# A change to a kernel

A Trainium2 kernel in raw Bass. Each change is traced through the code before it is run; then its result is given, and at the end why.

## The inputs

The reference program's inputs, by name, type and shape:

~~~text
x: float32 [6250, 64]
src: int32 [200000]
dst: int32 [200000]
edge_attr_64: float32 [200000, 64]
edge_weight1: float32 [200000, 1]
L0_gnn_Wa: float32 [64, 64]
L0_gnn_att_w: float32 [128, 1]
L0_gnn_Wg: float32 [64, 64]
L0_gnn_gate_w: float32 [192, 1]
L1_gnn_eng: float32 [64]
L1_gnn_enb: float32 [64]
L1_gnn_eW1: float32 [64, 256]
L1_gnn_eb1: float32 [256]
L1_gnn_eW2: float32 [256, 64]
L1_gnn_eb2: float32 [64]
L1_gnn_Wq: float32 [3, 64, 64]
L1_gnn_bq: float32 [3, 64]
L1_gnn_Wkn: float32 [3, 64, 64]
L1_gnn_bkn: float32 [3, 64]
L1_gnn_Wke: float32 [3, 64, 64]
L1_gnn_bke: float32 [3, 64]
L1_gnn_Wvn: float32 [3, 64, 64]
L1_gnn_bvn: float32 [3, 64]
L1_gnn_Wve: float32 [3, 64, 64]
L1_gnn_bve: float32 [3, 64]
L1_gnn_Wself: float32 [3, 64, 64]
L1_gnn_bself: float32 [3, 64]
L1_gnn_Wih: float32 [3, 64, 64]
L1_gnn_bih: float32 [3, 64]
L1_gnn_Whh: float32 [3, 64, 64]
L1_gnn_bhh: float32 [3, 64]
L1_gnn_Wout: float32 [3, 64, 64]
L1_gnn_bout: float32 [3, 64]
L1_gnn_n1g: float32 [3, 64]
L1_gnn_n1b: float32 [3, 64]
L1_gnn_n2g: float32 [3, 64]
L1_gnn_n2b: float32 [3, 64]
L1_gnn_mW1: float32 [3, 64, 256]
L1_gnn_mb1: float32 [3, 256]
L1_gnn_mW2: float32 [3, 256, 64]
L1_gnn_mb2: float32 [3, 64]
L1_gnn_ng: float32 [64]
L1_gnn_nb: float32 [64]
~~~

## The kernel

This version passes the check below. Parts that the changes do not touch are left out, as marked.

~~~python
import concourse.bass as bass
from concourse import mybir
from contextlib import ExitStack
P = 128
N = 6250
E = 200000
D = 64
H = 8
HD = D // H
L = 3
HID = 4 * D
C = 56
NCH = 28
CT = 40
T = C * NCH
EP = P * T
NT = 49
NPR = (NT + 1) // 2
NP = 2 * NPR * P
NW = NPR * P
# ... lines 21 to 30 left out
R1 = 2 * H + D
# ... lines 32 to 50 left out
BSELF, BIH, BHH, BOUT, MB2, N1G, N1B, N2G, N2B, NGC, NBC = range(11)
# ... lines 52 to 57 left out
def build(nc, A, out):
# ... lines 59 to 70 left out
    st1 = dram("st1", (EP + 1 + P, R1))
# ... lines 72 to 80 left out
    with ctx:
# ... lines 82 to 86 left out
        ident = sb("ident", [P, P])
        onesD = sb("onesD", [P, P])
# ... lines 89 to 118 left out
        cb = sb("cb", [P, 12])
        bgc = sb("bgc", [P, 1])
        bkv = sb("bkv", [P, 2, D])
        PS = ctx.enter_context(nc.psum_tensor("PS", [P, 8, 512], f32))
# ... lines 123 to 163 left out
        prep_dve, prep_pe = sem("prep_dve"), sem("prep_pe")
# ... lines 165 to 174 left out
        done1 = sem("done1")
# ... lines 176 to 187 left out
        own_pe, turn_pe, gate_pe, out_pe, var_pe, fold_pe = (sem(n) for n in ("own_pe", "turn_pe", "gate_pe", "out_pe", "var_pe", "fold_pe"))
# ... lines 189 to 191 left out
        c_x, c_out = sem("c_x"), sem("c_out")
# ... lines 193 to 284 left out
        xn0p = S0f[:, 0:2 * NPR * D]
        xn0 = xn0p[:, 0:NT * D].rearrange("p (t d) -> p t d", t=NT)
        tp0 = S0f[:, 2 * NPR * D:(2 * NPR + NT) * D].rearrange("p (t d) -> p t d", t=NT)
        tq0 = S0f[:, (2 * NPR + NT) * D:(2 * NPR + 2 * NT) * D].rearrange("p (t d) -> p t d", t=NT)
        n49 = [S0f[:, 2 * (NPR + NT) * D + NT * k:2 * (NPR + NT) * D + NT * (k + 1)] for k in range(8)]
# ... lines 290 to 296 left out
        SXt = sb("SXt", [P, R1 * (CX + 1)])
        S1 = sb("S1", [P, C, R1])
# ... lines 299 to 302 left out
        nbT = sb("nbT", [P, P])
        Mg = sb("Mg", [P, P])
        wm = sb("wm", [P, 3])
        sd = sb("sd", [P, 2 * NPR])
        rs = sb("rs", [P, 2 * NPR])
        ss = sb("ss", [P, 2 * NPR])
# ... lines 309 to 317 left out
        SXf = SXt[:, 0:R1 * CX]
        SX = SXf.rearrange("p (r x) -> p r x", x=CX)
        SXA = SXt[:, 0:R1 * (CT + 1)].rearrange("p (r x) -> p r x", x=CT + 1)
        SXB = SXt[:, R1 * (CT + 1):R1 * (CX + 1)].rearrange("p (r x) -> p r x", x=CX - CT)
# ... lines 322 to 324 left out
        q_all = PRf[:, 0:2 * NPR * D].rearrange("p (t d) -> p t d", d=D)
        nag = PRf[:, 0:2 * NPR * D]
        rows1 = Q1f[:, 0:NT * R1].rearrange("p (t w) -> p t w", t=NT)
        rden = Q1f[:, 4000:4000 + NT * H].rearrange("p (t h) -> p t h", t=NT)
        x1n = S1[:, :, :].rearrange("p c r -> p (c r)")[:, 0:NW]
# ... lines 330 to 340 left out
        def _(sp):
# ... lines 342 to 345 left out
            loads = ((Wa_s[:, :], A["Wa"]), (Wcat[:, 0:D], A["Wa"]), (Wcat[:, D:2 * D], A["Wg"]),
                     (attc[:, 0:1], A["att_w"][0:D, :]), (attc[:, 1:2], A["att_w"][D:2 * D, :]),
                     (Wcat[:, 131:132], A["gate_w"][0:D, :]), (Wcat[:, 129:130], A["gate_w"][2 * D:3 * D, :]),
                     (gw2r[:, :], A["gate_w"][D:2 * D, :].rearrange("d o -> o d").broadcast_to([P, D])),
                     (W1raw[0:D, :], A["eW1"]), (W1raw[D:P, :], A["eW1"]),
                     (engc[0:D, :], A["eng"].unsqueeze(1)), (engc[D:P, :], A["eng"].unsqueeze(1)),
                     (enbc[:, :], A["enb"].unsqueeze(1)),
                     (eb1c[:, :], A["eb1"].rearrange("(k p) -> p k", p=P)),
                     (b2c[0:D, :], A["eb2"].unsqueeze(1)), (b2c[D:P, :], A["eb2"].unsqueeze(1)),
# ... lines 355 to 358 left out
            def col(l, j, name, s):
                for q in range(2):
                    sp.dma_start(cb[q * D:(q + 1) * D, j:j + 1], A[name][bass.ds(l, 1), :].rearrange("o d -> d o"),
# ... lines 362 to 369 left out
            def table_weights(l):
# ... lines 371 to 376 left out
                for j, name in enumerate(("bq", "bkn", "bvn", "bke", "bve")):
                    sp.dma_start(bqkv[:, j, :], A[name][bass.ds(l, 1), :].broadcast_to([P, D])).then_inc(l_t, 16)
            sp.wait_ge(p_dve, 1)
            sp.dma_start(s2exp[0:EP, :].rearrange("(p k t) o -> p k (t o)", p=P, k=4),
                         zeros[:, 0:T // 4].unsqueeze(1).broadcast_to([P, 4, T // 4])).then_inc(p_z, 16)
            sp.dma_start(st0[EP:EP + 1, :], zeros[0:1, 0:R0]).then_inc(st0_pad, 16)
            sp.dma_start(st0[EP + 1:EP + 1 + P, :], zeros[:, 0:R0]).then_inc(st0_pad, 16)
            sp.dma_start(st1[EP:EP + 1, :], zeros[0:1, 0:R1]).then_inc(st1_pad, 16)
            sp.dma_start(st1[EP + 1:EP + 2, :], zeros[0:1, 0:R1]).then_inc(ea_out, 16)
            sp.dma_start(st1[EP + 2:EP + 1 + P, :], zeros[0:P - 1, 0:R1]).then_inc(st1_pad, 16)
# ... lines 387 to 408 left out
            def loads(c, u, index):
# ... lines 410 to 417 left out
                sp.dma_start(chunk_rows(qexp, D, c).rearrange("p (k n) -> p k n", k=8),
                             zeros[:, :].unsqueeze(1).broadcast_to([P, 8, C * D // 8])).then_inc(zq, 16)
# ... lines 420 to 424 left out
            def store_fixed(st, R, o):
                hold(sp, waits_sp, f_dve, o * 5 + 5)
                sp.dma_start(st[EP + 1:EP + 1 + P, :], wfix[:, 0:R]).then_inc(f_put, 16)
            store_fixed(st0, R0, 0)
# ... lines 429 to 439 left out
                for kh in range(2):
                    mat(l, mW2s[:, kh, :], "mW2", l_w, slice(kh * P, (kh + 1) * P))
                    sp.dma_start(mb1c[:, kh:kh + 1], A["mb1"][bass.ds(l, 1), kh * P:(kh + 1) * P].rearrange("o d -> d o"),
                                 allow_slow_non_contiguous=True).then_inc(l_w, 16)
            def store_table(m, half):
                for k in half:
                    hold(sp, waits_sp, t_dve, m * NTILE + tiles_of(k)[-1] + 1)
                    c0, w = BLK[k]
                    sp.dma_start(tabkv[2 * c0:2 * (c0 + w), :].rearrange("(t p) w -> p t w", p=P),
                                 nkv[k % 2][:, 0:2 * w].rearrange("p (t w) -> p t w", w=2 * D)).then_inc(a_out[k % 2], 16)
            def store_nodes(m, x=nX):
                sp.dma_start(tabq[:, :].rearrange("(t p) d -> p t d", p=P), q_all[:, :, :]).then_inc(q_dram, 16)
                sp.dma_start(xTd[:, :], x).then_inc(h_out, 16)
            def layer(l, more):
                def sources(c, u):
                    sp.wait_ge(seen1, l * NCH + c + 1)
                    sp.dma_start(srcI[:, u, :], src_pt[:, bass.ds(c * C, C)]).then_inc(idx1[u], 16)
                def queries(c):
                    sp.wait_ge(q_flat, l * NCH + c + 1)
                    sp.dma_start(QQ[:, 0:C * D], chunk_rows(qexp, D, c)).then_inc(q_in, 16)
                def features(c, u):
                    sp.wait_ge(done1, l * NCH + c + 1)
                    sp.dma_start(EA[:, u, :, :].rearrange("p a b -> p (a b)"),
                                 eaT[bass.ds(c, 1), :, :].rearrange("o p n -> (o p) n")).then_inc(ea_in[u], 16)
                for u in range(2):
                    sources(u, u)
                hold(sp, waits_sp, n_dve, l * NB + NB)
                sp.dma_start(hTd[:, :], nH).then_inc(h_out, 16)
                hold(sp, waits_sp, h_out, (l + 1) * 32)
                for k in range(2):
                    hold(sp, waits_sp, a_out[k], (l + 1) * (16 * ((NB + 1 - k) // 2)))
                for u in range(2):
                    features(u, u)
                if more:
                    table_weights(l + 1)
                hold(sp, waits_sp, q_put, (l + 1) * (16 * NT))
                hold(sp, waits_sp, q_first, (l + 1) * 16)
                sp.dma_start(qexp[0:EP, :].rearrange("(p t) d -> p t d", p=P)[:, 0, :], qb[:, :]).then_inc(q_done, 16)
                hold(sp, waits_sp, q_done, (l + 1) * 16)
                for u in range(2):
                    queries(u)
                update_weights(l)
                with sp.Fori(1, NCH // 2) as i:
                    for u in range(2):
# ... lines 484 to 492 stand in the diff
            sp.wait_ge(u_out, 16)
            sp.wait_ge(ea_out, 16 * (NCH + 1))
            with sp.Fori(0, L - 1) as l:
                layer(l, True)
                edge_weights(l + 1)
                store_table(l + 1, range(NB))
                store_nodes(l + 1)
            layer(L - 1, False)
            for q in range(2):
                for j, name in ((NGC, "ng"), (NBC, "nb")):
                    sp.dma_start(cb[q * D:(q + 1) * D, j:j + 1], A[name].unsqueeze(1), allow_slow_non_contiguous=True).then_inc(c_x, 16)
            sp.dma_start(x1n, x1Nd[:, :]).then_inc(c_x, 16)
            for k in range(NB):
                sp.wait_ge(o_dve, nth(0, k))
                c0, w = BLK[k]
                sp.dma_start(out[2 * c0:2 * (c0 + w), :].rearrange("(t p) d -> p t d", p=P),
                             nag[:, c0:c0 + w].rearrange("p (t d) -> p t d", d=D)).then_inc(c_out, 16)
            sp.wait_ge(c_out, 16 * NB)
        @block.gpsimd
        def _(pool):
            exact = dict(allow_small_or_imprecise_dtypes=True)
            nc.gpsimd.iota(iotaR[:, :], [[1, P]], base=0, channel_multiplier=0, **exact)
            nc.gpsimd.iota(iotaC[:, :], [[1, 1]], base=0, channel_multiplier=1, **exact)
            nc.gpsimd.iota(iotaPT[:, :], [[1, 1]], base=0, channel_multiplier=T, **exact)
            nc.gpsimd.iota(iotaFX[:, :], [[1, 1]], base=EP + 1, channel_multiplier=1, **exact)
            nc.gpsimd.iota(nodeE[:, :], [[P, NT]], base=EP, channel_multiplier=1, **exact)
            nc.gpsimd.iota(nodeN[:, :], [[P, NT]], base=0, channel_multiplier=1, **exact).then_inc(pool_c, 1)
            for first, w in ((0, NT), (NT, P)):
                last = nc.gpsimd.iota(rep[:, first * NT:(first + w) * NT].rearrange("p (w c) -> p w c", c=NT),
                                      [[1, w], [0, NT]], base=0, channel_multiplier=0, **exact)
            last.then_inc(pool_c, 1)
            def gathers(u, G, tab, got, steps=range(C)):
                for t in steps:
                    nc.gpsimd.indirect_dma_start(out=G[:, u, t, :], out_offset=None, in_=tab[:, :],
                                                 in_offset=IND(ap=srcI[:, u, t:t + 1], axis=0)).then_inc(got(t), 16)
            pool.wait_ge(k_dve, 3)
            for j in range(NT):
                nc.gpsimd.indirect_dma_start(out=blocks[:, j, :], out_offset=None, in_=A["dst"].rearrange("(b k) -> b k", k=BL),
                                             in_offset=IND(ap=blockI[:, j:j + 1], axis=0)).then_inc(k_got, 16)
            pool.wait_ge(n0_tab, 16 * NG)
            pool.wait_ge(idx0[0], 16)
            gathers(0, G0, tab0, lambda t: got0[0])
            pool.wait_ge(p_rp, 16)
# ... lines 536 to 568 left out
            with pool.Fori(0, L) as l:
# ... lines 570 to 580 left out
                with pool.Fori(0, NCH // 2) as i:
                    for u in range(2):
                        c = 2 * i + u
                        pool.wait_ge(idx1[u], l * (NCH // 2 * 16) + i * 16 + 16)
                        hold(pool, waits_pool, done1, l * NCH + c + 1)
# ... lines 586 to 588 left out
                fix_and_fetch(st1, R1, l + 1, [(st1_out, (l + 1) * (16 * (NCH + 1)) + 16)], rows1)
        @block.tensor
        def _(pe):
            mm, tr = nc.tensor.matmul, nc.tensor.transpose
            pe.wait_ge(oh_ready, 2)
            ohc = oh.rearrange("p (w c) -> p c w", c=NT)
            for t in range(NT):
                last = mm(PS[0:NT, 7, 0:P], ohc[:, t, 0:NT], ohc[:, t, NT:OHW], start=(t == 0), stop=(t == NT - 1))
# ... lines 597 to 599 left out
            tr(PS[0:D, 6, 0:D], Wa_s[:, :], ident[0:D, 0:D])
            mm(PS[:, 6, 128:129], W1raw[0:D, 0:P], enbc[:, :], start=True, stop=True)
            mm(PS[:, 6, 129:130], W1raw[0:D, P:2 * P], enbc[:, :], start=True, stop=True).then_inc(p_pe, 1)
            pe.wait_ge(k_dve, 1)
            mm(PS[0:NT, 7, P:P + 1], tri[0:NT, 0:NT], cumR[0:NT, P - 1:P], start=True, stop=True).then_inc(k_pe, 1)
            pe.wait_ge(p_dve, 4)
            mm(PS[0:D, 6, 64:66], WaT[:, :], attc[:, :], start=True, stop=True).then_inc(p_pe, 1)
            pe.wait_ge(k_dve, 2)
            tr(PS[:, 7, 256:256 + NT], priorR[0:NT, :], ident[0:NT, 0:NT]).then_inc(k_pe, 1)
            pe.wait_ge(p_dve, 5)
            pe.sem_inc(n0_free, 1)
            with pe.Fori(0, NG) as g:
                hold(pe, waits_pe, n0_x, 16 * g + 16)
                for j in range(TG):
                    last = tr(PSf[0:D, 2048 + j * P:2048 + (j + 1) * P], xg[:, j, :], ident[:, :])
                last.then_inc(n0_pe, 1)
                pe.wait_ge(n0_act, 4 * g + 1)
                for j in range(TG):
                    last = mm(PSf[:, j * 256:j * 256 + 132], xTg[0:D, j * P:(j + 1) * P], Wcat[:, :], start=True, stop=True)
                last.then_inc(n0_pe, 1)
            pe.wait_ge(k_dve, 4)
            tr(PS[0:NT, 6, 0:P], firstF[:, :], ident[:, :]).then_inc(k_pe, 1)
            pe.wait_ge(k_dve, 5)
            mm(PS[0:NT, 7, 0:1], ident[0:NT, 1:NT + 1], startR[0:NT, 0:1], start=True, stop=True).then_inc(k_pe, 1)
            pe.wait_ge(n0_act, 4 * NG)
            pe.wait_ge(k_dve, 6)
            tr(PS[:, 2, 0:NT], endR[0:NT, :], ident[0:NT, 0:NT])
            tr(PS[0:V1, 4, 0:P], F1b[:, :], ident[:, :])
            tr(PS[0:V1, 5, 0:P], F2b[:, :], ident[:, :]).then_inc(k_pe, 1)
            pe.wait_ge(p_dve, PD_END)
            def turn(u, s):
                for j in range(4):
                    t = 8 * s + 2 * j
                    last = tr(PS[:, 0, j * P:(j + 1) * P], xe[:, u, t:t + 2, :].rearrange("p a d -> p (a d)"), ident[:, :])
                last.then_inc(m_pe, 1)
            def fix(V, o, maxes, fm):
                pe.wait_ge(f_dve, o * 5 + 1)
                if fm is not None:
                    tr(PS[0:D, 2, 0:P], fm, ident[:, :])
                tr(PS[0:V, 0, 0:P], MX[:, 0:V], ident[:, :])
                tr(PS[0:V, 1, 0:P], maxes, ident[:, :]).then_inc(f_pe, 1)
                pe.wait_ge(f_dve, o * 5 + 3)
                if fm is not None:
                    tr(PS[:, 5, 0:D], FMT[:, 1, :], ident[0:D, 0:D])
                tr(PS[:, 3, 0:V], sh[0:V, 0, :], ident[0:V, 0:V])
                tr(PS[:, 4, 0:V], sh[0:V, 1, :], ident[0:V, 0:V]).then_inc(f_pe, 1)
            def edges(c, u, ahead):
                pe.wait_ge(xn_ready, c + 1)
                turn(u, 0)
                for s in range(PT):
                    pe.wait_ge(m_act, 42 * c + (1 if s == 0 else 6 * s))
                    for kh in range(2):
                        for r in range(2):
                            rows = slice(r * D, (r + 1) * D)
                            last = mm(PS[:, 1 + 2 * r + kh, :], W1s[rows, kh * P:(kh + 1) * P], xT8[rows, :], start=True, stop=True)
# ... lines 655 to 657 left out
                    for kh in range(2):
                        pe.wait_ge(m_act, 42 * c + 6 * s + 3 + 2 * kh)
                        for r in range(2):
                            last = mm(PS[r * D:(r + 1) * D, 5, :], W2raw[:, kh, :], hid8[:, r, kh, :], start=(kh == 0), stop=(kh == 1))
# ... lines 662 to 671 left out
            def turn_nodes(half, banks):
                for k in half:
                    c0, w = BLK[k]
                    pe.wait_ge(u_norm, k + 1)
                    for j in range(w // P):
                        m = c0 // P + j
                        last = tr(PS[:, banks[k], j * P:(j + 1) * P], xn0p[:, m * P:(m + 1) * P], ident[:, :])
                    last.then_inc(u_turn, 1)
            def table_bias(m):
                hold(pe, waits_pe, l_t, m * (16 * NTW) + 16 * NTW)
                hold(pe, waits_pe, prep_dve, 2 * m + 1)
                return mm(PS[:, 7, 0:3 * D], nbT[0:D, :], Wqkv[0:D, 0:3 * D], start=True, stop=True)
            def update_bias(l):
                hold(pe, waits_pe, l_w, l * (16 * NLW) + 16 * NLW)
                mm(PS[:, 7, 3 * D:3 * D + 2], onesD[:, :], cb[:, BOUT:MB2 + 1], start=True, stop=True)
                for kh in range(2):
                    last = mm(PS[:, 7, 3 * D + 2 + kh:3 * D + 3 + kh], mW1s[0:D, kh * P:(kh + 1) * P], cb[0:D, N2B:N2B + 1],
                              start=True, stop=True)
                return last
            def tiles(m, some, x=nX, ready=None):
                for i in some:
# ... lines 693 to 698 left out
                    for q in range(2):
                        rows, cols = slice(q * D, (q + 1) * D), slice(3 * D * q, 3 * D * (q + 1))
                        last = mm(table_part(i, q), x[rows, c:c + P], Wqkv[rows, cols], start=True, stop=True)
                    last.then_inc(t_pe, 1)
            def spreads(m, blocks, squared=nB3, banks=SBANK):
                for k in blocks:
                    hold(pe, waits_pe, t_act, nth(m, k))
                    for i in tiles_of(k):
                        c = BLK[k][0] + TILE[i][1] * P
                        last = mm(PS[:, banks[k], 2 * i:2 * i + 2], squared[:, c:c + P], onesD[:, 0:P:D], start=True, stop=True)
                    if k in HALVES[1] or k == HALVES[0][-1]:
                        last.then_inc(s_pe, 1)
            def mean_squares(m, squared=nB3):
                hold(pe, waits_pe, t_dve, (m + 1) * NTILE)
                for k in range(NB):
                    c0, w = BLK[k]
                    mm(PS[:, k, 0:w], onesD[:, :], squared[:, c0:c0 + w], start=True, stop=True).then_inc(n_pe, 1)
            def edges1(l):
                hold(pe, waits_pe, l_e, l * (16 * NEW) + 16 * NEW)
                with pe.Fori(0, NCH // 2) as i:
                    for u in range(2):
                        n = l * NCH + 2 * i + u
                        pe.wait_ge(ea_in[u], l * (NCH // 2 * 16) + i * 16 + 16)
                        for s in range(PT):
# ... lines 723 to 725 left out
                            for j in range(4):
                                last = mm(PS[:, b + j // 2, 2 * P * (j % 2):2 * P * (j % 2) + 2 * P], EA[:, u, 4 * s + j, :], Wkvp[:, :],
                                          start=True, stop=True)
                            last.then_inc(kv_ready, 1)
                fix(V1, l + 1, lastc[:, H:R1], None)
            def own(l):
                hold(pe, waits_pe, b_x, l * 32 + 32)
                for k in range(NB):
                    c0, w = BLK[k]
                    mm(PS[:, k, 0:w], Wn[:, 0, :], nH[:, c0:c0 + w], start=True, stop=True).then_inc(own_pe, 1)
                hold(pe, waits_pe, own_act, l * NB + NB)
            def turned(l, k):
                c0, w = BLK[k]
                hold(pe, waits_pe, sums_ready, nth(l, k))
                for j in range(w // P):
                    last = tr(PS[:, k, j * P:(j + 1) * P], nag[:, c0 + j * P:c0 + (j + 1) * P], ident[:, :])
                last.then_inc(turn_pe, 1)
            def gates(l, k):
                c0, w = BLK[k]
                hold(pe, waits_pe, agg_act, nth(l, k))
                mm(PS[:, k, 0:w], Wn[:, 1, :], nB2[:, c0:c0 + w], start=True, stop=False)
                mm(PS[:, k, 0:w], Wn[:, 2, :], nH[:, c0:c0 + w], start=False, stop=True).then_inc(gate_pe, 1)
            def output(l, k):
                c0, w = BLK[k]
                hold(pe, waits_pe, mix_dve, nth(l, k))
                mm(PS[:, k, 0:w], Wn[:, 3, :], nB4[:, c0:c0 + w], start=True, stop=True).then_inc(out_pe, 1)
            def variances(l, blocks):
                for k in blocks:
                    c0, w = BLK[k]
                    hold(pe, waits_pe, sq_act, nth(l, k))
                    mm(PS[:, k, 0:w], onesD[:, :], nB3[:, c0:c0 + w], start=True, stop=True).then_inc(var_pe, 1)
            def hidden(l, h, kh):
                half = HALVES[h]
                for i, k in enumerate(half):
# ... lines 760 to 768 left out
                    for q in range(2):
                        rows = slice(q * D, (q + 1) * D)
                        last = mm(PS[:, HBANK[k][q], 0:w], mW1s[rows, kh * P:(kh + 1) * P], nB5[rows, c0:c0 + w], start=True, stop=True)
                    last.then_inc(hid_pe[kh], 1)
            def folded(l, h):
                half = HALVES[h]
                for k in half:
                    c0, w = BLK[k]
                    hold(pe, waits_pe, hid_act[1], nth(l, k if h == 0 else half[-1]))
                    for n, src in enumerate(HIDDEN):
                        kh, q = n // 2, n % 2
                        last = mm(PS[q * D:(q + 1) * D, k, 0:w], mW2s[:, kh, :], src[:, c0:c0 + w], start=(kh == 0), stop=(kh == 1))
                    last.then_inc(fold_pe, 1)
            def closing(k):
                c0, w = BLK[k]
                hold(pe, waits_pe, fold_dve, nth(L - 1, k))
                if k in HALVES[1]:
                    hold(pe, waits_pe, y_dve, HALVES[1].start)
                for j in range(w // P):
                    last = mm(PS[:, CBANK[k], j * P:(j + 1) * P], nX[:, c0 + j * P:c0 + (j + 1) * P], Mg[:, :], start=True, stop=True)
                last.then_inc(c_pe, 1)
            def first_half(l, prep):
                own(l)
                turned(l, 0)
                gates(l, 0)
                turned(l, 1)
                gates(l, 1)
                hold(pe, waits_pe, prep_dve, prep)
                output(l, 0)
                turned(l, 2)
                gates(l, 2)
                output(l, 1)
                output(l, 2)
                variances(l, HALVES[0])
                hidden(l, 0, 0)
                hidden(l, 0, 1)
                folded(l, 0)
            turn_nodes(HALVES[0], UBANK)
            spreads(0, HALVES[0], sq0)
            table_bias(0).then_inc(prep_pe, 1)
            pe.wait_ge(prep_dve, 2)
            tiles(0, range(0, 12), xT0)
            pe.wait_ge(u_copy, len(HALVES[0]))
            pe.wait_ge(s_act, 1)
            turn_nodes(HALVES[1], UBANK)
            pe.wait_ge(u_copy, HALVES[1].start + 1)
            tiles(0, range(12, 16), xT0)
            spreads(0, HALVES[1], sq0)
            pe.wait_ge(u_copy, NB)
            tiles(0, range(16, NTILE), xT0)
            mean_squares(0, sq0)
            with pe.Fori(0, L - 1) as l:
                edges1(l)
                table_bias(l + 1)
                update_bias(l).then_inc(prep_pe, 1)
                first_half(l, 2 * l + 4)
                turned(l, 3)
                turned(l, 4)
                tiles(l + 1, range(0, 4), ready=l)
                spreads(l + 1, HALVES[0])
                turned(l, 5)
                hold(pe, waits_pe, s_act, (l + 1) * (1 + len(HALVES[1])) + 1)
                turned(l, 6)
                for k in HALVES[1]:
                    gates(l, k)
                tiles(l + 1, range(4, 8), ready=l)
                for k in HALVES[1]:
                    output(l, k)
                variances(l, HALVES[1])
                tiles(l + 1, range(8, 12), ready=l)
                hidden(l, 1, 0)
                hidden(l, 1, 1)
                folded(l, 1)
                tiles(l + 1, range(12, 16), ready=l)
                spreads(l + 1, HALVES[1])
                tiles(l + 1, range(16, NTILE), ready=l)
# ... lines 845 to 858 stand in the diff
            variances(l, HALVES[1])
            for k in HALVES[0]:
                closing(k)
            hidden(l, 1, 0)
            hidden(l, 1, 1)
            folded(l, 1)
            for k in HALVES[1]:
                closing(k)
                spreads(L, [k])
        @block.scalar
        def _(act):
            f = nc.scalar.activation
            with act.Fori(0, NG) as g:
                act.wait_ge(n0_pe, 2 * g + 1)
                f(xTg[0:D, :], PSf[0:D, 2048:2048 + GN], ACT.Copy).then_inc(n0_act, 1)
                act.wait_ge(n0_free, g + 1)
                act.wait_ge(n0_pe, 2 * g + 2)
                w = PSf[:, 0:2048].rearrange("p (t w) -> p t w", w=256)
                f(tg[:, :, :], w[:, 0:TG, 0:132], ACT.Copy).then_inc(n0_act, 1)
                f(s2n[:, bass.ds(g * TG, TG)], w[:, 0:TG, 130], ACT.Copy).then_inc(n0_act, 1)
                f(xg1[:, bass.ds(g * TG, TG)], w[:, 0:TG, 131], ACT.Copy).then_inc(n0_act, 1)
            act.wait_ge(p_dve, PD_END)
            act.sem_inc(xe_free, 2)
            def features(c, k):
                act.wait_ge(m_pe, 28 * c + k)
                f(xT8[:, :], PS[:, 0, :], ACT.Copy).then_inc(m_act, 1)
            def squares(c, u):
                act.wait_ge(cen_ready, c + 1)
                f(S0r[:, :, 0:D], xe[:, u, :, :], ACT.Square).then_inc(sq_ready, 1)
            def weights(m, c0, c1):
                act.wait_ge(d0_ready, m + 1)
                f(hold8f[:, 0:8 * (c1 - c0 + 1)].rearrange("p (h x) -> p h x", x=c1 - c0 + 1),
                  dd0[:, 0, c0:c1 + 1].unsqueeze(1).broadcast_to([P, 8, c1 + 1 - c0]), ACT.Exp)
                f(gain[:, c0:c1], dd0[:, 1, c0 + 1:c1 + 1], ACT.Exp).then_inc(e0_ready, 1)
            def roots(c):
                act.wait_ge(var_ready, c + 1)
                f(sd8[:, :], rs8[:, :], ACT.Sqrt, bias=epsc[:, 0:1], scale=1.0 / D).then_inc(sqrt_ready, 1)
            def fix_exp(V, o, scale):
                act.wait_ge(f_dve, o * 5 + 2)
                f(abE[0:V, :, :], ab[0:V, :, :], ACT.Exp, scale=scale).then_inc(f_act, 1)
                act.wait_ge(f_dve, o * 5 + 4)
                f(abE[:, :, 0:V], ab[:, :, 0:V], ACT.Exp, scale=scale).then_inc(f_act, 1)
            def last_states(c):
                act.wait_ge(st0_out, 16 * c + 16)
# ... lines 903 to 984 left out
            def own(l):
                for k in range(NB):
                    c0, w = BLK[k]
                    act.wait_ge(own_pe, nth(l, k))
                    f(nB4[:, c0:c0 + w], PS[:, k, 0:w], ACT.Identity, bias=cb[:, BSELF:BSELF + 1]).then_inc(own_act, 1)
# ... lines 990 to 1043 left out
            def layer(l):
# ... lines 1045 to 1048 left out
                def edges1(c, u, ahead):
# ... lines 1050 to 1056 left out
                    if ahead:
                        query(n + 1)
                        weights(m, SX, slice(1, CX), gate8f)
                        act.wait_ge(done1, n + 3)
# ... lines 1061 to 1063 left out
                        act.dma_start(chunk_rows(st1, R1, c), S1[:, :, :].rearrange("p c w -> p (c w)")).then_inc(st1_out, 16)
                    else:
# ... lines 1066 to 1070 left out
                        act.dma_start(chunk_rows(st1, R1, c)[:, 0:CT * R1],
                                      S1[:, 0:CT, :].rearrange("p c w -> p (c w)")).then_inc(st1_out, 16)
                        weights(m + 1, SXB, slice(CT + 1, CX), gate8f[:, 0:H * (CX - CT)])
                        act.wait_ge(done1, n + 3)
                        f(S1[:, CT:C, :], SXB[:, :, 1:].rearrange("p r c -> p c r"), ACT.Copy).then_inc(s_rows, 1)
                        act.wait_ge(s_rows, n + 2)
                        act.dma_start(chunk_rows(st1, R1, c)[:, CT * R1:C * R1],
# ... lines 1078 to 1098 left out
            with act.Fori(0, L - 1) as l:
# ... lines 1100 to 1124 left out
            l = L - 1
# ... lines 1126 to 1128 left out
            for k in HALVES[0]:
                square_of_x(L, k, l)
            for k in HALVES[1]:
                gate(l, k)
            node_root(L, HALVES[0], CLOSE_SBANK)
# ... lines 1134 to 1141 left out
            square_of_x(L, 3, l)
            square_of_x(L, 4, l)
            node_root(L, [3])
            square_of_x(L, 5, l)
            square_of_x(L, 6, l)
            for k in (4, 5, 6):
                node_root(L, [k])
# ... lines 1149 to 1155 left out
        def _(dve):
            v = nc.vector
            tt, ts, stt, cp, red = v.tensor_tensor, v.tensor_scalar, v.scalar_tensor_tensor, v.tensor_copy, v.tensor_reduce
            scan = v.tensor_tensor_scan
            settle = dve.drain
            def along(ap, shape):
                return ap.unsqueeze(len(shape) - 1).broadcast_to(shape)
            v.memset(zeros[:, :], 0.0)
            v.memset(epsc[:, :], 1e-5)
            v.memset(onesD[:, :], 0.0)
# ... lines 1166 to 1170 left out
            v.memset(onesD[0:D, 0:D], 1.0 / D)
            v.memset(onesD[D:P, D:P], 1.0 / D)
            settle().then_inc(p_dve, 1)
            dve.wait_ge(pool_c, 1)
            ts(ident[:, :], iotaR[:, :], iotaC[:, 0:1], None, ALU.is_equal)
            ts(tri[:, :], iotaR[:, :], iotaC[:, 0:1], None, ALU.is_gt).then_inc(p_dve, 1)
            dve.wait_ge(d_in, 16)
            ts(hiI, sample, 7, None, ALU.logical_shift_right)
            ts(loI, sample, 127, None, ALU.bitwise_and)
# ... lines 1180 to 1184 left out
            for first, w, of in ((0, NT, hiB), (NT, P, loB)):
                cols = slice(first * NT, (first + w) * NT)
                tt(oh[:, cols].rearrange("p (w c) -> p w c", c=NT), rep[:, cols].rearrange("p (w c) -> p w c", c=NT),
                   of.unsqueeze(1).broadcast_to([P, w, NT]), ALU.is_equal).then_inc(oh_ready, 1)
# ... lines 1189 to 1192 left out
            cp(F1b[:, :], dstF[:, 0:1].broadcast_to([P, V1]))
            cp(F2b[:, :], dstF[:, T - 1:T].broadcast_to([P, V1]))
            dve.wait_ge(w_in, 16 * NWIN)
            ts(W1s[:, :], W1raw[:, :], engc[:, 0:1], None, ALU.mult)
# ... lines 1197 to 1202 left out
            tt(priorR[0:NT, :], cumR[0:NT, :], histR[0:NT, :], ALU.subtract)
# ... lines 1204 to 1209 left out
            ts(priorR[0:NT, :], priorR[0:NT, :], baseC[0:NT, 0:1], None, ALU.add)
# ... lines 1211 to 1215 left out
            ts(blockF[:, :], PS[:, 7, 256:256 + NT], -1.0, 0.0, ALU.add, ALU.max)
# ... lines 1217 to 1222 left out
            tt(below, blocksF, nodeN[:, :].unsqueeze(2).broadcast_to([P, NT, BL]), ALU.is_lt)
# ... lines 1224 to 1236 left out
            ts(lastF[:, :], PS[:, 2, 0:NT], -1.0, None, ALU.add)
            tt(degn[:, :], PS[:, 2, 0:NT], firstF[:, :], ALU.subtract)
            settle()
            ts(neF[:, :], degn[:, :], 0.0, None, ALU.is_gt)
            ts(partI[:, :], lastF[:, :], 1.0 / T, None, ALU.mult)
# ... lines 1242 to 1246 left out
            tt(partF[:, :], partF[:, :], crossF[:, :], ALU.subtract)
            settle()
            stt(crossF[:, :], partF[:, :], float(T), firstF[:, :], ALU.mult, ALU.is_gt)
            stt(partF[:, :], partF[:, :], float(EP + 1), lastF[:, :], ALU.add, ALU.subtract)
# ... lines 1251 to 1257 left out
            ts(endI[:, :], tmpN[:, :], float(EP), None, ALU.add)
            settle()
            tt(tmpN[:, :], firstF[:, :], nodeE[:, :], ALU.subtract)
# ... lines 1261 to 1277 left out
            ts(gmask[:, :], gF[0:V1, :], -1.0, BIG, ALU.add, ALU.mult)
            dve.wait_ge(rp_first, 16)
            tt(vF[:, 0:1], rpF[:, 0:1], iotaPT[:, :], ALU.is_lt)
            ts(vF[:, 1:2], iotaPT[:, :], float(T), None, ALU.add)
            tt(vF[:, 2:3], rpF[:, 1:2], iotaFX[:, :], ALU.subtract)
# ... lines 1283 to 1298 left out
            def centred(c, u, loaded):
# ... lines 1300 to 1303 left out
                ts(side, mu8[:, :], 1.0 / D, None, ALU.mult)
                settle()
                tt(X, X, along(side, [P, C, D]), ALU.subtract).then_inc(cen_ready, 1)
# ... lines 1307 to 1316 left out
            def attend(c, u, i, last=False):
# ... lines 1318 to 1334 left out
                else:
                    masks(0, CT)
                    cp(SYA[:, :, 0:1], lastc[:, :].unsqueeze(2))
# ... lines 1338 to 1351 left out
            def masks(c0, c1):
                ts(mask8f[:, 0:8 * (c1 - c0 + 1)].rearrange("p (h x) -> p h x", x=c1 - c0 + 1),
                   contC[:, c0:c1 + 1].unsqueeze(1).broadcast_to([P, 8, c1 - c0 + 1]), -1.0, BIG, ALU.add, ALU.mult)
            def attended(m, u, c0, c1, S):
# ... lines 1356 to 1369 left out
                tt(dd0[:, 1, xs], al0[:, xs], S[:, 0, 1:], ALU.subtract)
                settle()
                tt(dd0[:, 0, xs], dd0[:, 0, xs], S[:, 0, 1:], ALU.subtract).then_inc(d0_ready, 1)
                tt(S[:, 3 + D:R0, 1:], G[:, :, D:2 * D].rearrange("p t k -> p k t"),
                   side[:, c0:c1].unsqueeze(1).broadcast_to([P, D, w]), ALU.mult)
# ... lines 1375 to 1380 left out
                tt(S[:, 2:2 + D, 1:], G[:, :, 0:D].rearrange("p t k -> p k t"),
                   gain[:, c0:c1].unsqueeze(1).broadcast_to([P, D, w]), ALU.mult)
# ... lines 1383 to 1402 left out
            def fix(V, o, state, spread, copied, fm):
# ... lines 1404 to 1419 left out
                tt(ab[0:V, 1, :], MXT[0:V, :], MT[0:V, :], ALU.subtract)
                settle()
                tt(ab[0:V, 0, 1:P], ab[0:V, 0, 1:P], MT[0:V, 1:P], ALU.subtract).then_inc(f_dve, 1)
# ... lines 1423 to 1437 left out
                tt(ab[:, 0, 0:V], PS[:, 3, 0:V], wide[:, 0, 0:V], ALU.subtract)
                tt(ab[:, 1, 0:V], MX[:, 0:V], wide[:, 0, 0:V], ALU.subtract)
# ... lines 1440 to 1451 left out
            def spread0(row):
                cp(MX[:, 0:V0 - 1], row[:, 0:1].broadcast_to([P, V0 - 1]))
# ... lines 1454 to 1456 left out
            ts(n49[3], degn[:, :], 1.0, None, ALU.max)
            settle()
            v.reciprocal(n49[2], n49[3])
            def node_state(k):
# ... lines 1461 to 1463 left out
                ts(n49[0][:, at], rows0[:, at, 1], 1e-30, None, ALU.max)
                tt(tp0[:, at, :], rows0[:, at, 3 + D:R0], gw2r[:, :].unsqueeze(1).broadcast_to([P, n, D]), ALU.mult)
# ... lines 1466 to 1484 left out
                ts(n49[6][:, at], n49[6][:, at], 1.0 / D, None, ALU.mult)
                settle()
                tt(xn0[:, at, :], xn0[:, at, :], along(n49[6][:, at], [P, n, D]), ALU.subtract)
# ... lines 1488 to 1499 left out
            def centred_weights(l):
                dve.wait_ge(l_w, l * (16 * NLW) + 16 * NLW)
                tt(bgc[:, :], cb[:, BIH:BIH + 1], cb[:, BHH:BHH + 1], ALU.add)
# ... lines 1503 to 1505 left out
                ts(wm[:, :], wm[:, :], 1.0 / D, None, ALU.mult)
                settle()
                for q in range(2):
                    rows, cols = slice(q * D, (q + 1) * D), slice(q * D, (q + 1) * D)
                    ts(Wn[rows, 3, cols], Wn[rows, 3, cols], wm[rows, 0:1], None, ALU.subtract)
                for kh in range(2):
                    ts(mW2s[:, kh, :], mW2s[:, kh, :], wm[:, 1 + kh:2 + kh], None, ALU.subtract)
            def update_folds():
                tt(cb[:, BOUT:MB2 + 1], cb[:, BOUT:MB2 + 1], PS[:, 7, 3 * D:3 * D + 2], ALU.subtract)
                tt(mb1c[:, :], mb1c[:, :], PS[:, 7, 3 * D + 2:3 * D + 4], ALU.add)
                ts(mW1s[:, :], mW1s[:, :], cb[:, N2G:N2G + 1], None, ALU.mult)
            def table_start(m):
                dve.wait_ge(l_t, m * (16 * NTW) + 16 * NTW)
                cp(nbT[0:D, :], cb[0:D, N1B:N1B + 1].broadcast_to([D, P]))
                tt(bkv[:, :, :], bqkv[:, 1:3, :], bqkv[:, 3:5, :], ALU.add)
                settle().then_inc(prep_dve, 1)
            def table_folds():
# ... lines 1523 to 1525 left out
                ts(Wqkv[:, :], Wqkv[:, :], cb[:, N1G:N1G + 1], None, ALU.mult)
# ... lines 1527 to 1540 left out
                        part = table_part(i, q)
                        stt(nkv[k % 2][:, 2 * D * (t - t0):2 * D * (t - t0 + 1)], part[:, D:3 * D], rs[:, t:t + 1],
                            bkv[:, :, :].rearrange("p a d -> p (a d)"), ALU.mult, ALU.add)
                        stt(q_all[:, t, :], part[:, 0:D], rs[:, t:t + 1], bqkv[:, 0, :], ALU.mult, ALU.add)
                    settle().then_inc(t_dve, 1)
            def hidden_states(m, x=nX):
                for k in range(NB):
                    c0, w = BLK[k]
                    dve.wait_ge(n_act, nth(m, k))
                    tt(nB5[:, c0:c0 + w], x[:, c0:c0 + w], nB4[:, c0:c0 + w], ALU.mult)
                    settle()
                    ts(nH[:, c0:c0 + w], nB5[:, c0:c0 + w], cb[:, N1G:N1G + 1], cb[:, N1B:N1B + 1], ALU.mult, ALU.add)
                    settle().then_inc(n_dve, 1)
            def sums(l, k):
                c0, w = BLK[k]
                t0, t1 = 2 * c0 // P, min(2 * (c0 + w) // P, NT)
                dve.wait_ge(rows_got[k], (l + 2) * (16 * (t1 - t0)))
                won = rows1[:, t0:t1, H:R1].rearrange("p t (j h) -> p t j h", h=H)
                ts(rden[:, t0:t1, :], won[:, :, 0, :], 1e-16, None, ALU.add)
                settle()
                v.reciprocal(rden[:, t0:t1, :], rden[:, t0:t1, :])
                settle()
                tt(nag[:, t0 * D:t1 * D].rearrange("p (t h d) -> p t d h", h=H, d=HD),
                   won[:, :, 1:HV, :],
                   rden[:, t0:t1, :].unsqueeze(2).broadcast_to([P, t1 - t0, HD, H]), ALU.mult)
                settle().then_inc(sums_ready, 1)
            def mix(l, k):
                c0, w = BLK[k]
                dve.wait_ge(gate_act, nth(l, k))
                tt(nB4[:, c0:c0 + w], nB4[:, c0:c0 + w], nB2[:, c0:c0 + w], ALU.subtract)
                settle()
                tt(nB4[:, c0:c0 + w], nB4[:, c0:c0 + w], nB3[:, c0:c0 + w], ALU.mult)
                settle()
                tt(nB4[:, c0:c0 + w], nB4[:, c0:c0 + w], nB2[:, c0:c0 + w], ALU.add).then_inc(mix_dve, 1)
            def onto_x(k, bias):
                c0, w = BLK[k]
                return stt(nX[:, c0:c0 + w], PS[:, k, 0:w], cb[:, bias:bias + 1], nX[:, c0:c0 + w], ALU.add, ALU.add)
            def add_output(l, k):
                dve.wait_ge(out_pe, nth(l, k))
                onto_x(k, BOUT).then_inc(out_dve, 1)
            def add_folded(l, k):
                dve.wait_ge(fold_pe, nth(l, k))
                onto_x(k, MB2).then_inc(fold_dve, 1)
            def normed(l, k):
# ... lines 1585 to 1591 stand in the diff
                add_output(l, 0)
                mix(l, 1)
                sums(l, 2)
# ... lines 1595 to 1600 stand in the diff
                sums(l, 4)
                for k in HALVES[0]:
# ... lines 1603 to 1608 stand in the diff
            def closing(k):
                c0, w = BLK[k]
                dve.wait_ge(c_pe, nth(0, k))
                tt(nB2[:, c0:c0 + w].rearrange("p (t d) -> p t d", d=D), PS[:, CBANK[k], 0:w].rearrange("p (t d) -> p t d", d=D),
                   per_node(k), ALU.mult)
                settle()
                tt(nB2[:, c0:c0 + w], nB2[:, c0:c0 + w], x1n[:, c0:c0 + w], ALU.add).then_inc(y_dve, 1)
            def out_sums(k):
                c0, w = BLK[k]
                t0, t1 = columns(k)
                dve.wait_ge(y_act, nth(0, k))
                red(ss[:, t0:t1], nB5[:, c0:c0 + w].rearrange("p (t d) -> p t d", d=D), AX.X, ALU.add).then_inc(ss_dve, 1)
            def outs(k):
                c0, w = BLK[k]
                t0, t1 = columns(k)
                dve.wait_ge(ss_act, nth(0, k))
                v.reciprocal(rs[:, t0:t1], sd[:, t0:t1])
                settle()
                tt(nag[:, c0:c0 + w].rearrange("p (t d) -> p t d", d=D), nB2[:, c0:c0 + w].rearrange("p (t d) -> p t d", d=D),
                   per_node(k), ALU.mult).then_inc(o_dve, 1)
            node_state(0)
            node_state(1)
            node_state(2).then_inc(u_var, 1)
            node_norm(0)
            node_state(3)
            dve.wait_ge(u_turn, 1)
            table_start(0)
            node_state(4)
            dve.wait_ge(prep_pe, 1)
            table_folds()
            settle().then_inc(prep_dve, 1)
            node_roots(0, HALVES[0])
            tables(0, 0)
            node_state(5)
            tables(0, 1)
            node_state(6).then_inc(u_var, 1)
            node_norm(1)
            tables(0, 2)
            for k in HALVES[1]:
                node_roots(0, [k])
                tables(0, k)
            dve.wait_ge(ea_out, 16 * (NCH + 1))
            v.memset(SX[:, :, C:CX], 0.0)
            v.memset(Qf[:, :, 0:1], 0.0)
            settle()
            dve.sem_inc(done1, 2)
# ... lines 1655 to 1661 left out
            def layer(l):
                v.memset(gate8[:, :, 0:1], 0.0)
                def scored(u, n, m, c0, c1, S, before):
# ... lines 1665 to 1673 left out
                    cp(S[:, H:R1, 0:1], before)
# ... lines 1675 to 1678 left out
                    tt(score8[:, :, xs], score8[:, :, xs], S[:, 0:H, 1:], ALU.subtract)
                    settle()
                    tt(gates[:, :, 1:], gates[:, :, 1:], S[:, 0:H, 1:], ALU.subtract).then_inc(d1_ready, 1)
                    dve.wait_ge(e1_ready, 2 * m + 1)
                    tt(S[:, 2 * H:R1, 1:].rearrange("p (j h) x -> p j h x", h=H),
                       G1[:, u, c0:c1, D:2 * D].rearrange("p t (h d) -> p d h t", h=H),
                       score8[:, :, xs].unsqueeze(1).broadcast_to([P, HD, H, w]), ALU.mult)
# ... lines 1686 to 1690 left out
                def part_gates(c, c0, c1):
                    gates = gate8f[:, 0:H * (c1 - c0 + 1)].rearrange("p (h x) -> p h x", x=c1 - c0 + 1)
                    v.memset(gates[:, :, 0:1], -BIG)
                    ts(gates[:, :, 1:], cont[:, bass.ds(c * C + c0, c1 - c0)].unsqueeze(1).broadcast_to([P, H, c1 - c0]), -1.0, BIG,
# ... lines 1695 to 1697 left out
                def edges1(i, u, last):
# ... lines 1699 to 1701 left out
                    cp(gate8[:, :, 1:CX], cont[:, bass.ds(c * C, C)].unsqueeze(1).broadcast_to([P, H, C]))
                    if last:
                        cp(lastc[:, 0:R1], SX[:, :, C])
# ... lines 1705 to 1713 left out
                    if last:
                        part_gates(c, 0, CT)
                        part_max(0, CT, lastc[:, 0:H].unsqueeze(2))
                    else:
                        ts(gate8f, gate8f, -1.0, BIG, ALU.add, ALU.mult)
                    for s in range(PT):
# ... lines 1720 to 1730 left out
                        if last and 8 * s + 8 == CT:
                            scored(u, n, m, 0, CT, SXA, lastc[:, H:R1].unsqueeze(2))
                            settle().then_inc(part1, 1)
                            part_gates(c, CT, C)
                            part_max(CT, C, SXA[:, 0:H, CT:CT + 1])
                    if last:
                        scored(u, n, m + 1, CT, C, SXB, SXA[:, H:R1, CT:CT + 1])
                    else:
                        scored(u, n, m, 0, C, SX, SX[:, H:R1, C:CX])
                    settle().then_inc(done1, 1)
                with dve.Fori(0, NCH // 2 - 1) as i:
                    edges1(i, 0, False)
                    edges1(i, 1, False)
                edges1(NCH // 2 - 1, 0, False)
                edges1(NCH // 2 - 1, 1, True)
                cp(lastc[:, 0:R1], SXB[:, :, C - CT])
                settle()
                def spread1(row):
                    cp(MX[:, 0:V1].rearrange("p (j h) -> p j h", h=H), row[:, 0:H].unsqueeze(1).broadcast_to([P, HV, H]))
                fix(V1, l + 1, None, lambda: spread1(lastc), lambda: spread1(rfix), False)
                join(V1, H, wide[:, 0, 0:H], R1, False)
                v.memset(nag[:, NT * D:], 0.0)
            with dve.Fori(0, L - 1) as l:
                layer(l)
                table_start(l + 1)
                centred_weights(l)
                dve.wait_ge(prep_pe, l + 2)
                table_folds()
                update_folds()
                settle().then_inc(prep_dve, 1)
                first_half(l)
                node_roots(l + 1, HALVES[0])
                tables(l + 1, 0)
                for k in HALVES[1]:
                    mix(l, k)
                for k in HALVES[1]:
                    add_output(l, k)
                tables(l + 1, 1)
                for k in HALVES[1]:
                    normed(l, k)
                tables(l + 1, 2)
                for k in HALVES[1]:
                    add_folded(l, k)
                for k in HALVES[1]:
                    node_roots(l + 1, [k])
                    tables(l + 1, k)
# ... lines 1777 to 1795 stand in the diff
                add_output(l, k)
            node_roots(L, HALVES[0])
            for k in HALVES[1]:
                normed(l, k)
            for k in HALVES[0]:
                closing(k)
            for k in HALVES[1]:
                add_folded(l, k)
            for k in HALVES[0]:
                out_sums(k)
            for k in HALVES[1]:
                node_roots(L, [k])
                closing(k)
            for k in HALVES[0]:
                outs(k)
            for k in HALVES[1]:
                out_sums(k)
            for k in HALVES[1]:
                outs(k)
        first.close()
        second.close()
_INS = {'x': 'x', 'src': 'src', 'dst': 'dst', 'edge_attr_64': 'edge_attr_64', 'edge_weight1': 'edge_weight1',
        'Wa': 'L0_gnn_Wa', 'att_w': 'L0_gnn_att_w', 'Wg': 'L0_gnn_Wg', 'gate_w': 'L0_gnn_gate_w'}
_INS.update({n: 'L1_gnn_' + n for n in (
    'eng', 'enb', 'eW1', 'eb1', 'eW2', 'eb2', 'Wq', 'bq', 'Wkn', 'bkn', 'Wke', 'bke', 'Wvn', 'bvn', 'Wve', 'bve',
    'Wself', 'bself', 'Wih', 'bih', 'Whh', 'bhh', 'Wout', 'bout', 'n1g', 'n1b', 'n2g', 'n2b',
    'mW1', 'mb1', 'mW2', 'mb2', 'ng', 'nb')})
_TABLE_WEIGHTS = ('n1g', 'n1b', 'Wq', 'Wkn', 'Wvn', 'Wke', 'Wve', 'bq', 'bkn', 'bvn', 'bke', 'bve')
def kernel(**inputs):
    import numpy as _np
    import concourse.bacc as _bacc
    from concourse import mybir as _mybir
    from concourse.bass_utils import run_bass_kernel_spmd as _run
    nc = _bacc.Bacc("TRN2", target_bir_lowering=False, num_devices=1)
    rows = {'x': (NP, 0), 'src': (EP, 0), 'dst': (EP, N), 'edge_attr_64': (EP, 0), 'edge_weight1': (EP, 0)}
    arrays, aps = {}, {}
    for short, name in _INS.items():
        a = _np.ascontiguousarray(inputs[name])
        if short in rows:
            n, fill = rows[short]
            padded = _np.full((n,) + a.shape[1:], fill, a.dtype)
            padded[:a.shape[0]] = a
            a = padded
        if short in _TABLE_WEIGHTS:
# ... lines 1840 to 1846 left out
~~~

## The check

Each version is built for the chip and then run in the instruction-level simulator with its race detector on. The run must end, and the outputs must be finite and agree with the reference within bounds. A version can fail by a data race, a semaphore race, a deadlock, NaN or inf, wrong values, a read of memory that it has not written, or a refusal by the build. The simulator fills memory that was never written with NaN and refuses most reads of bytes that still belong to an earlier tile.

## Change 1, to the kernel above

~~~diff
--- before.py
+++ after.py
@@ -484,9 +484,10 @@
                         sources(2 * i + u, u)
                         queries(2 * i + u)
                         features(2 * i + u, u)
-                store_fixed(st1, R1, l + 1)
+                sp.wait_ge(done1, (l + 1) * NCH + 1)
                 sp.dma_start(nH, hTd[:, :]).then_inc(b_x, 16)
                 sp.dma_start(nX, xTd[:, :]).then_inc(b_x, 16)
+                store_fixed(st1, R1, l + 1)
             store_table(0, range(NB))
             store_nodes(0, xT0)
             sp.dma_start(x1Nd[:, :], xn0p).then_inc(u_out, 16)
@@ -845,14 +846,15 @@
                 mean_squares(l + 1)
             l = L - 1
             edges1(l)
-            pe.wait_ge(prep_dve, 2 * L + 1)
-            mm(PS[:, 7, 256:256 + P], nbT[:, :], Mg[:, :], start=True, stop=True)
             update_bias(l).then_inc(prep_pe, 1)
-            first_half(l, 2 * L + 2)
+            first_half(l, 2 * L + 1)
+            pe.wait_ge(prep_dve, 2 * L + 2)
+            mm(PS[:, 7, 256:256 + P], nbT[:, :], Mg[:, :], start=True, stop=True).then_inc(prep_pe, 1)
             for k in HALVES[1]:
                 turned(l, k)
             for k in HALVES[1]:
                 gates(l, k)
+            pe.wait_ge(prep_dve, 2 * L + 3)
             spreads(L, HALVES[0], banks=CLOSE_SBANK)
             for k in HALVES[1]:
                 output(l, k)
@@ -1585,7 +1587,19 @@
                 c0, w = BLK[k]
                 dve.wait_ge(inv_act, nth(l, k))
                 tt(nB5[:, c0:c0 + w], nX[:, c0:c0 + w], nB4[:, c0:c0 + w], ALU.mult).then_inc(norm_dve, 1)
-            def first_half(l):
+            def closing_start():
+                dve.wait_ge(c_x, 80)
+                cp(nbT[:, :], cb[:, NBC:NBC + 1].broadcast_to([P, P]))
+                tt(Mg[:, :], ident[:, :], onesD[:, :], ALU.subtract)
+                settle().then_inc(prep_dve, 1)
+            def closing_folds():
+                dve.wait_ge(prep_pe, L + 2)
+                ts(Mg[:, :], Mg[:, :], cb[:, NGC:NGC + 1], None, ALU.mult)
+                cp(nbT[:, :], PS[:, 7, 256:256 + P])
+                settle().then_inc(prep_dve, 1)
+                tt(x1n.rearrange("p (m w) -> p m w", w=P), x1n.rearrange("p (m w) -> p m w", w=P),
+                   nbT[:, :].unsqueeze(1).broadcast_to([P, NPR, P]), ALU.add)
+            def first_half(l, closes=False):
                 sums(l, 0)
                 mix(l, 0)
                 sums(l, 1)
@@ -1595,6 +1609,8 @@
                 add_output(l, 1)
                 mix(l, 2)
                 add_output(l, 2)
+                if closes:
+                    closing_start()
                 for k in HALVES[0]:
                     normed(l, k)
                 sums(l, 3)
@@ -1603,6 +1619,8 @@
                     add_folded(l, k)
                 sums(l, 5)
                 sums(l, 6)
+                if closes:
+                    closing_folds()
             def per_node(k):
                 t0, t1 = columns(k)
                 return rs[:, t0:t1].unsqueeze(2).broadcast_to([P, t1 - t0, D])
@@ -1777,19 +1795,11 @@
                 hidden_states(l + 1)
             l = L - 1
             layer(l)
-            dve.wait_ge(c_x, 80)
-            cp(nbT[:, :], cb[:, NBC:NBC + 1].broadcast_to([P, P]))
-            tt(Mg[:, :], ident[:, :], onesD[:, :], ALU.subtract)
-            settle().then_inc(prep_dve, 1)
             centred_weights(l)
             dve.wait_ge(prep_pe, L + 1)
             update_folds()
-            ts(Mg[:, :], Mg[:, :], cb[:, NGC:NGC + 1], None, ALU.mult)
-            cp(nbT[:, :], PS[:, 7, 256:256 + P])
             settle().then_inc(prep_dve, 1)
-            tt(x1n.rearrange("p (m w) -> p m w", w=P), x1n.rearrange("p (m w) -> p m w", w=P),
-               nbT[:, :].unsqueeze(1).broadcast_to([P, NPR, P]), ALU.add)
-            first_half(l)
+            first_half(l, True)
             for k in HALVES[1]:
                 mix(l, k)
             for k in HALVES[1]:
~~~

### Trace

1. Hunks in order.
 - SP `layer`: adds `sp.wait_ge(done1, (l + 1) * NCH + 1)` and puts the two `b_x` loads (nH from hTd, nX from xTd) ahead of `store_fixed`.
 - PE last layer: drops the wait for prep_dve 2L+1, passes 2L+1 to first_half, moves the nbT/Mg matmul (bank 7, columns 256 to 383) behind first_half with a prep_pe increment, and adds a wait for prep_dve 2L+3 before spreads.
 - DVE: defines `closing_start` and `closing_folds` (c_x, nbT, Mg, x1n, prep_dve, prep_pe).
 - DVE: calls them at two points of first_half.
 - DVE tail: removes the old statements and passes `True`.

2. What does the new SP wait stand for? DVE runs `dve.sem_inc(done1, 2)` once, then one `settle().then_inc(done1, 1)` per chunk.
 - After chunk c of layer l, done1 = l*28 + c + 3. For l=0 the wait is 29, reached at c=26.
 - For l=1 it is 57, again c=26 (28+29=57). For l=2 it is 85, c=26.
 - So chunk 27, on slot u=1, may still be running when nH and nX are overwritten. The old code waited for `f_dve, o * 5 + 5`, behind chunk 27 and the fix.

3. Which bytes are nH and nX? Their definitions are in left-out lines. Each is NW = 25*128 = 3200 floats wide if it covers the nodes, 6400 together.
 - A G1 slot is C*2D = 56*128 = 7168 floats, so both would fit in slot 0. An EA slot has 28*128 = 3584 floats, so the pair would need both EA slots.
 - For slot-0 storage the value is right. The pool gathers for chunk c hold on `done1, l * NCH + c + 1`, and c = 28 gives exactly the new value, the point where slot 0 has no reader left.
 - DVE chunk 27 reads `G1[:, u, c0:c1, ...]` and PE reads `EA[:, u, ...]` with u=1.
 - If the pair lay in EA slot 1, or in QQ, which has a single buffer, chunk 27 would still read those bytes and this would be a data race.
 - The hold on h_out before `features` hints at some sharing with EA, but the a_out hold stands beside it and the printed lines do not fix the layout. This stays open as a risk.

4. Are hTd and xTd ready that early? SP holds `h_out, (l + 1) * 32` before features, so both stores have landed at full count before the loop. No later write to either comes before these loads in SP's order. For l+1, `store_nodes` follows layer l and waits for table work, which lies after own and hence after b_x. Sources are settled.

5. Consumers of b_x: PE `own` holds `b_x, l * 32 + 32`, two full DMAs of 16 per layer. Both loads of one layer share the semaphore, but only the total is awaited. PE reaches `own` only after edges1 and fix, so an earlier arrival of b_x releases nothing early. DVE's `onto_x` on nX follows out_pe, which follows own on PE.

6. store_fixed now comes after. It still waits f_dve o*5+5 and increments f_put. The SP waits before it are done1 (which DVE reaches without b_x) and nothing else. PE's fix stands before own, so f_dve does not need b_x either. No cycle. The c_x loads and the x1n load into S1 still follow store_fixed on SP.

7. Count prep_dve with L=3. table_start(0) gives 1 and the folds 2. The two loop trips give 3, 4, 5, 6.
 - In the last layer the fold settle is 7, closing_start 8, closing_folds 9.
 - PE: `first_half(l, 2 * L + 1)` holds 7, which covers update_folds and centred_weights. The matmul waits for 8 and spreads for 9.
 - In the loop, first_half gets 2l+4 = 4 and 6, unchanged. All agree.

8. Count prep_pe. table_bias(0) gives 1; the trips give 2 and 3; update_bias gives 4 = L+1; the moved matmul gives 5 = L+2, the value closing_folds waits for. Only one producer engine.

9. Does the later sequence deadlock? DVE at closing_start needs c_x 80: four cb loads plus x1n is five, times 16 = 80. SP issues them after f_dve, already past.
 - DVE at closing_folds needs PE through folded(l, 0), whose inputs are hid_act from norm results. DVE made these in normed, ahead of closing_folds.
 - PE before the moved matmul does not need sums 3 to 6 or mix 3 to 6.
 - PE's wait for 9 comes after turned and gates of HALVES[1]; those need the sums, which DVE finished before closing_folds, and ACT. DVE then waits on gate_act for mix 3. No cycle.

10. Bank 7. Could the matmul meet hidden-layer data, since HBANK may name bank 7? PE's folded(l, 0) holds `hid_act[1], nth(l, k)` for every k in the first half, so ACT's reads of those banks are complete before PE writes.
 - DVE's earlier read of columns 192 to 195 in update_folds is before prep_dve 7. `start=True` clears bits of the bank, yet no accumulation group is open there: gates uses banks k, folded closed its groups.
 - DVE reads 256:384 only after prep_pe 5, attached to the matmul itself. PE's neighbours during that read are turned and gates in banks 3 to 6.
 - If CLOSE_SBANK includes 7, the wait for 9 orders the spreads after `cp(nbT, PS...)`, whose settle carries the increment. The PSUM collision rule of the Trainium skill's PSUM page (two engines, same bank and quadrant) is respected.

11. nbT and Mg. closing_start overwrites nbT after PE's table_bias(2), whose completion DVE saw through prep_pe 3. A settle separates the writes from the increment.
 - closing_folds rewrites Mg and nbT after prep_pe 5, so PE's read is over. The settle before x1n's add closes nbT's read-after-write on DVE.
 - PE `closing` reads Mg after fold_dve of block k. In passing order closing(0) follows `pe.wait_ge(prep_dve, 2 * L + 3)`, so it sees the scaled Mg. `fold_dve` for HALVES[0] now fires before the scaling, so that count alone would no longer show it.

12. x1n is read by DVE closing(k), after mix, add_output and normed with several settles in between. Its load is covered by c_x 80 before the add. Values: nb enters through cp from cb NBC, the matmul gives nb times (I − mean) as before, and Mg is scaled afterwards as before. The arithmetic is unchanged. Operands are legal: DVE reads one PSUM input, and x1n is 3200 = 25*128 for the rearrange.

13. ACT's left-out lines could hold waits on prep_dve or on c_x. None printed does, so no renumbering fault is shown.

14. Weighing: the closing hunks agree in counts, banks and order. The riskiest access is the early DMA into nH and nX while chunk 27 runs. The printed value matches the rule by which a slot-0 load for "chunk 28" would be released, which favours a layout made for it. Should the layout touch slot 1, a single buffer or a fix temporary, a data race would come first. The forecast is a pass, with that reservation; the closing line is `sp.wait_ge(done1, (l + 1) * NCH + 1)`.

Verdict before the run: it passes the check (chance of passing: 67 in 100).

### Result

The version failed with a data race.

~~~text
PsumBankConflict: PSUM bank conflict (core 0): DVE READ(PS) and the earlier PE WRITE(PS) both use PSUM bank 3, partitions 0-31, and nothing orders them: the earlier instruction is PE instruction #5399 and engine DVE is only synchronized with PE instructions through #5392.
Prior Instruction I-4414 :  PE Matmult out=[dt.float32@PS_set+1536:[[4096, 128], [1, 512]]] in=[dt.float32@G1_set+4736:[[14336, 128], [1, 512]], dt.float32@Wn_set:[[512, 128], [1, 128]]] start_tensor_calc=True stop_tensor_calc=True tile_size=(128, 128) tile_position=(0, 0)  update:S[own_pe]++1
Current Instruction I-8536 : DVE TensorTensor out=[dt.float32@wide_set:[[144, 128], [1, 72]]] in=[dt.float32@MX_set:[[72, 128], [1, 72]], dt.float32@PS_set+1536:[[4096, 128], [1, 72]]] op=AluOpType.max 
~~~

## Trying a fix

The message sets DVE's max of `MX` and PS bank 3 into `wide`, the fix's read, against PE #5399, `own`'s k=3 matmul with `own_pe`. DVE knows PE only through #5392, likely the fix's last transpose: three `update_bias` matmuls and four of `own` then reach 5399. In the loop, `table_bias` still waits for `prep_dve` after DVE's layer. The last layer lost `pe.wait_ge(prep_dve, 2 * L + 1)`, while the early `b_x` loads no longer follow `f_dve`. Either order had protected the fix's reads; deleting the PE wait sets off this last-layer fault. PE needs a completion signal from DVE's whole layer before `update_bias`. A drain increment there covers `join` too, which an `f_dve` wait might not, and restores count 8 for `update_folds`; the closing counts become 9 and 10.

~~~diff
--- before.py
+++ after.py
@@ -847,7 +847,8 @@
             l = L - 1
             edges1(l)
+            pe.wait_ge(prep_dve, 2 * L + 1)
             update_bias(l).then_inc(prep_pe, 1)
-            first_half(l, 2 * L + 1)
-            pe.wait_ge(prep_dve, 2 * L + 2)
+            first_half(l, 2 * L + 2)
+            pe.wait_ge(prep_dve, 2 * L + 3)
             mm(PS[:, 7, 256:256 + P], nbT[:, :], Mg[:, :], start=True, stop=True).then_inc(prep_pe, 1)
             for k in HALVES[1]:
@@ -855,5 +856,5 @@
             for k in HALVES[1]:
                 gates(l, k)
-            pe.wait_ge(prep_dve, 2 * L + 3)
+            pe.wait_ge(prep_dve, 2 * L + 4)
             spreads(L, HALVES[0], banks=CLOSE_SBANK)
             for k in HALVES[1]:
@@ -1796,4 +1797,5 @@
             l = L - 1
             layer(l)
+            settle().then_inc(prep_dve, 1)
             centred_weights(l)
             dve.wait_ge(prep_pe, L + 1)
~~~

The drain increment makes `prep_dve` 7 after all fix reads, so `own` cannot write their banks first. DVE reaches it without `update_bias` or `own`, so the wait closes no cycle. The later counts are 8, 9 and 10, and any left-out wait for 8 keeps its old meaning as to `update_folds`. The early loads and the closing statements stay moved. Left-out users of bank 7, `nbT` or the early-loaded bytes remain the risk of a second fault, but a pass is more likely. Chance of passing: 80 in 100.

The patched version passed the check.

The run confirms that the restored order closes the conflict and that the counts 7 to 10 fit; the version was not run on a chip. The patch cures the fault. The early loads and the moved closing statements stay. What it gives up is the last layer's overlap of `update_bias` and `own` with DVE's fix and `join`. That `join` needed this cover was not tested alone. The message asks for less than the try's "whole layer before `update_bias`": `own` must come after DVE's last reads of its banks in `fix`. It names neither `update_bias`, which writes bank 7, nor `join`, whose lines are left out. Moving the two `b_x` loads back behind `store_fixed` should also order `own`, but it would take back the early loads; that was not run, and it rests on the left-out lines of `join` raising the last `f_dve` count after these reads.

## Why change 1 failed

The Trainium skill's PSUM page gives the rule: two engines must not access one bank and quadrant at once, so a later TensorE write needs an order behind VectorE's last read. Before the change, the PE wait for 7 and the `b_x` loads behind `store_fixed` each gave it. A chip would be harmed: `own` can overwrite the values before DVE takes them, and an overlap raises `PSUM_COLLISION`.

The trace in hindsight. Step 5 went wrong: "PE reaches `own` only after edges1 and fix, so an earlier arrival of b_x releases nothing early." It took PE's last transpose in `fix` for the end of the fix. `tt(ab[:, 0, 0:V], PS[:, 3, 0:V], wide[:, 0, 0:V], ALU.subtract)` shows DVE reading bank 3 after those transposes.

Step 6 saw that `store_fixed` moved behind the loads but tested only for a cycle. Step 7 recounted prep_dve correctly for the failing version, yet never asked what the dropped wait for 7 had ordered. Its 7 is raised after the folds, and PE first waits for it ahead of `output`, which comes after `own`.

Step 10 examined only bank 7 for the early part of the layer, so its closing claim that the PSUM collision rule is respected was false. Step 14's claim that the closing hunks agree in order was false too.

Step 3's worry about chunk 27 is eased for nH. The message places its operand at `G1_set+4736` with 512 columns, ending at 5248 inside slot 0 of 7168. The early loads remain in the patched version, which passed the race detector.

To carry over. When a cross-engine wait is dropped or a DMA that gated an engine is issued earlier, list the later PSUM writes of that engine, and find what orders each behind the other engine's last access to that bank and quadrant. The engine's next wait ends the list only if it can be met no earlier than that last access: here the waits for `l_w` and `b_x` stood before `own` and gave no such order.
